# A change to a kernel

A Trainium2 kernel in raw Bass for eight cores. Each change is traced through the code before it is run; then its result is given, and at the end why.

## The inputs

From the reference program:

~~~python
kernel_name = 'mk_adaln_ffn_d2_seqx_r4_e9cbd0'
~~~

The reference program's inputs, by name, type and shape, before any split over the cores:

~~~text
x: float32 [64, 64, 1024]
cond_128: float32 [64, 128]
fside_S_0: float32 [64]
L0_cond_W0: float32 [128, 128]
L0_cond_b0: float32 [128]
L0_cond_W1: float32 [128, 128]
L0_cond_b1: float32 [128]
L0_cond_W2: float32 [128, 8]
L0_cond_b2: float32 [8]
L0_cond_weight: float32 [8, 64, 64, 1]
L0_cond_bias_k: float32 [8, 64]
L0_ffn_A: float32 [64, 16, 1024]
L0_ffn_B: float32 [64, 1024, 16]
L0_ffn_Wr: float32 [64, 1024]
L1_cond_weight: float32 [64, 16, 9]
L1_cond_c_weight: float32 [64, 128]
L1_ffn_qw: int32 [1024, 1024]
L1_ffn_sw: float32 []
L1_ffn_bias: float32 [1024]
~~~

## The kernel

This version passes the check below. Parts that the changes do not touch are left out, as marked.

~~~python
import numpy as np
import concourse.bass as bass
from concourse import mybir
from contextlib import ExitStack
NCORES = 8
def adaln_ffn_core(nc, x, xa, mlp, rowvec, mixk, wr, a1, an, b, q, conv_taps, sw, bias, out):
    f32, f32r, bf16, i32 = mybir.dt.float32, mybir.dt.float32r, mybir.dt.bfloat16, mybir.dt.int32
    ALU, ACT, AX = mybir.AluOpType, mybir.ActivationFunctionType, mybir.AxisListType
    P = 128
    T, _, L = x.shape
    NG, CG = 4, 16
    C = NG * CG
    BT = P // C
    NB = BT * T
    NK = rowvec.shape[1] - C - P - T
    ROWS = T * P
    E = HID = P
    LC = L // P
    KX = wr.shape[1] // LC
    JC = an.shape[0]
    R = JC * P // KX
    D = NO = L
    HALF = 512
    KH = JC // 2
    SCALING = 32.0 / R
    LOWEST = -3.4028234663852886e38
    PH = P // CG
    M = L // PH
    PAD = 4
    NQ = 2
    OG = C // NG
    assert M == P and PH * OG == P and BT == 2 and NB * C == ROWS == HALF and D == 2 * HALF and JC * P == 2 * HALF
    EMB, W0, B0, W1, B1, W2 = 0, NB, NB + HID, NB + HID + 1, NB + 2 * HID + 1, NB + 2 * HID + 2
    B2, FSIDE, SEL, OF = 0, NK, NK + C, NK + C + P
    WK = 0
    CW = WK + C * NK
    OWN = CW + C
    DIAG = OWN + BT
    BIAS_K = DIAG + NK
    BIAS_OWN = BIAS_K + P
    MIXK = BIAS_OWN + NK
    with ExitStack() as ctx:
        base = -(-nc.sbuf_base // 64) * 64
        SIZE = {f32: 4, f32r: 4, i32: 4, bf16: 2}
        free = [base]
        def sb(name, shape, dt=f32, at=free):
            size = SIZE[dt]
            for n in shape[1:]:
                size *= n
            here = at[0]
            at[0] += -(-size // 32) * 32
            return nc.alloc_sbuf_tensor_at(name, shape, dt, offset=here)
# ... lines 53 to 55 left out
        NRAW = 4
# ... lines 57 to 79 left out
        NLATE = 3
        early_at = [b_hi_end - NLATE * D * 4]
        early2_at = [b_lo_end - NLATE * D * 2]
# ... lines 83 to 114 left out
        wr_parts = sb("wr_parts", [P, LC, 2 * KX], f32r, xb_at)
        wr_raw = sb("wr_raw", [P, LC, KX], f32, xb_at)
# ... lines 117 to 121 left out
        bias_hi = sb("bias_hi", [P, T, P], f32r, stage_at)
        ones_r = sb("ones_r", [P, P], f32r, stage_at)
        assert stage_at[0] <= stage_end
        mlp_sb = sb("mlp_sb", [P, NB + 2 * HID + 2 + NK], f32, early_at)
        mixk_sb = sb("mixk_sb", [P, MIXK], f32, early_at)
        rowvec_sb = sb("rowvec_sb", [NB, NK + C + P + T], f32, early_at)
        h_mlp = sb("h_mlp", [HID, 2, NB], f32, early_at)
        ones = sb("ones", [P, P], f32, early_at)
        l_max = sb("l_max", [NB, 1], f32, early_at)
# ... lines 131 to 133 left out
        l_of = sb("l_of", [NB, T, NK], f32, early_at)
# ... lines 135 to 138 left out
        rsw = sb("rsw", [P, KX], f32, early_at)
# ... lines 140 to 148 left out
        e_inv = sb("e_inv", [P, T], f32, early2_at)
        gates = sb("gates", [P, T, P // KX, KX], f32, early2_at)
        ctx_own = sb("ctx_own", [NB, C], f32, early2_at)
        filler = sb("filler", [P, HALF], bf16, early2_at)
        assert early2_at[0] <= b_lo_end
        s_cut = prod[:, 0, :, :].rearrange("p c k -> p (c k)")[:, 0:T * KX].rearrange("p (t k) -> p t k", k=KX)
        s_rest = prod[:, 1, :, :].rearrange("p c k -> p (c k)")[:, 0:T * KX].rearrange("p (t k) -> p t k", k=KX)
        s_exp = prod[:, 0, :, :].rearrange("p c k -> p (c k)")[:, T * KX:2 * T * KX].rearrange("p (t k) -> p t k", k=KX)
        ctx_rows = nc.dram_tensor("ctx_rows", [NB, C], f32, kind="Internal").ap()
        x1_phases = nc.dram_tensor("x1_phases", [T, PH, P, M], f32, kind="Internal").ap()
        ps = ctx.enter_context(nc.psum_tensor("ps", [P, 8, HALF], f32))
        P0 = (0, 1, 2, 3)
        SC_T, SMALL, AGG_B = 4, 5, 7
        MLP, LOGITS, ATT, CTX = 0, 2 * NB, 2 * NB + NK, 2 * NB + (1 + T) * NK
        P1 = (6, 7, 0, 4)
        SC, RSW, G_T = 0, T * KX, 1
        MIX = ((2, 3, 4, 5), (6, 7, 0, 1), (6, 7, 0, 1), (6, 7, 0, 1))
        X1 = ((2, 3), (4, 5), (2, 3), (2, 3))
        X1_USER = (None, None, 0, 2)
        Z = (4, 6)
        Y = (0, 1)
        YCUT = [((0, HALF), (HALF, HALF))] * T
        def sem(name):
            return ctx.enter_context(nc.semaphore(name))
        mlp_in, rowvec_in, mixk_in = sem("mlp_in"), sem("rowvec_in"), sem("mixk_in")
        x_in = [sem(f"x_in{t}") for t in range(T)]
        wr_in, taps_in, bias_in = sem("wr_in"), sem("taps_in"), sem("bias_in")
        raw_in = [sem(f"raw_in{i}") for i in range(len(slots))]
        zeroed, consts, filler_sb = sem("zeroed"), sem("consts"), sem("filler_sb")
        hid_ps, hid_sb, logits_ps, att_ps = sem("hid_ps"), sem("hid_sb"), sem("logits_ps"), sem("att_ps")
        soft, soft_exp, l_of_sb, att_sb, att_own_sb = sem("soft"), sem("soft_exp"), sem("l_of_sb"), sem("att_sb"), sem("att_own_sb")
# ... lines 180 to 186 left out
        ctx_ps, ctx_sb, ctx_out, ctx_in = sem("ctx_ps"), sem("ctx_sb"), sem("ctx_out"), sem("ctx_in")
        b_own_step = sem("b_own_step")
        wr_hi_sb, wr_lo_sb, rsw_sb, rs_sb = sem("wr_hi_sb"), sem("wr_lo_sb"), sem("rsw_sb"), sem("rs_sb")
# ... lines 190 to 204 left out
        LOADS = [(("xa", 0), 4), (("xa", 1), 5), (("xa", 2), 6), (("xa", 3), 7), (("xa", 4), 8), (("xa", 5), 9),
# ... lines 206 to 211 left out
        ORDER = [load for load, _ in LOADS]
        SLOT = dict(LOADS)
        SOURCE = {"xa": xa, "a1": a1, "an": an, "b": b, "q": q}
        def users(which, n):
            place = ORDER.index((which, n))
            return [load for load in ORDER[:place] if SLOT[load] == SLOT[which, n]]
        def raw_of(which, n):
            return slots[SLOT[which, n]]
        def raw_arrived(which, n):
            return raw_in[SLOT[which, n]], 16 * (len(users(which, n)) + 1)
        def upper(plane):
            return plane.bitcast(bf16).rearrange("p (n two) -> p n two", two=2)[:, :, 1]
        def a_lo_of(c):
            return a_lo[:, c, :]
        def a1_raw(c):
            return raw_of("a1", c // 2)[:, c % 2 * HALF:(c % 2 + 1) * HALF]
        def pair(t, half):
            at = MIX[t][2 * half]
            return ps[:, at:at + 2, :].rearrange("p k n -> p (k n)").rearrange("p (c u n) -> p c u n", u=2, n=P)
        block = ctx.enter_context(nc.Block())
        @block.sync
        def _(sp):
            def raw_free(which, n):
                if which == "xa":
                    sp.wait_ge(x_lo_sb, n + 1)
                    sp.wait_ge(a0_lo_sb, n + 1)
                elif which == "a1":
                    sp.wait_ge(a1_lo_sb, 2 * n + 2)
                elif which == "an":
                    sp.wait_ge(rs_sb, n + 1)
                elif which == "b":
                    sp.wait_ge(b_lo_sb, n + 1)
                else:
                    sp.wait_ge(q_sb, n + 1)
            def load(which, n):
                if users(which, n):
                    raw_free(*users(which, n)[-1])
                slot = SLOT[which, n]
                dst = slots[slot][:, :]
                sp.dma_start(dst.bitcast(i32) if which == "q" else dst, SOURCE[which][n, :, :]).then_inc(raw_in[slot], 16)
            sp.dma_start(mlp_sb[:, :], mlp).then_inc(mlp_in, 16)
            load("xa", 0)
            sp.dma_start(rowvec_sb[:, :], rowvec).then_inc(rowvec_in, 16)
            load("xa", 1)
            load("xa", 2)
            sp.dma_start(mixk_sb[:, :], mixk).then_inc(mixk_in, 16)
            load("xa", 3)
            load("xa", 4)
            sp.dma_start(wr_raw[:, :, :].rearrange("p c k -> p (c k)"), wr).then_inc(wr_in, 16)
            for c in range(5, LC):
                load("xa", c)
# ... lines 263 to 266 left out
            for n in range(3):
                load("b", n)
            sp.wait_ge(ctx_sb, 1)
            sp.dma_start(ctx_rows, ctx_own[:, :]).then_inc(ctx_out, 16)
            for n in range(4, JC):
                load("an", n)
# ... lines 273 to 276 left out
            sp.dma_start(xb[:, 0, :], x[0, :, :]).then_inc(x_in[0], 16)
            sp.wait_ge(rsw_sb, 1)
            sp.wait_ge(agg_b_ps, 1)
            sp.dma_start(xb[:, 1, :], x[1, :, :]).then_inc(x_in[1], 16)
# ... lines 281 to 283 left out
            load("b", 7)
            sp.wait_ge(gates_sb, 1 + P // KX)
            sp.dma_start(xb[:, 3, :], x[3, :, :]).then_inc(x_in[3], 16)
            sp.dma_start(taps_raw[:, :, :, :].rearrange("p q g n -> p (q g n)"), conv_taps).then_inc(taps_in, 16)
            sp.dma_start(sw_bc[:, :], sw.broadcast_to([P, 1])).then_inc(bias_in, 16)
            sp.dma_start(bias_bc[:, :], bias.broadcast_to([P, NO])).then_inc(bias_in, 16)
            sp.dma_start(ctx_bc[:, :], ctx_rows.rearrange("(one b) o -> one (b o)", one=1)
                         .broadcast_to([P, NB * C])).then_inc(ctx_in, 16)
            for n in range(LC):
                load("q", n)
            def to_runs(t):
                sp.wait_ge(x1_ph_sb, 2 * (t + 1))
                sp.dma_start(x1_phases[t].rearrange("h r m -> r h m"), x1_ph[:, :, :]).then_inc(x1_phases_in[t], 16)
                if t == 0:
                    sp.wait_ge(runs_zeroed, 2)
                else:
                    sp.wait_ge(runs_lo_sb, BT * t)
                sp.wait_ge(x1_phases_in[t], 16)
                for lo, m0 in ((0, 1), (PAD, 0)):
                    sp.dma_start(runs[lo * CG:(lo + PAD) * CG, :, m0:m0 + M],
                                 x1_phases[t, PAD - lo:2 * PAD - lo, :, :].rearrange("h (c a) m -> (h c) a m", c=CG)).then_inc(runs_in[t], 16)
            def store(t):
                for h in range(2):
                    sp.wait_ge(y_sb, 2 * t + h + 1)
                    hs = slice(h * HALF, (h + 1) * HALF)
                    sp.dma_start(out[t, :, hs], xb[:, t, hs]).then_inc(y_out, 16)
# ... lines 310 to 315 left out
        def _(pool):
            pool.memset(ident[:, :], 0.0).then_inc(zeroed, 1)
            pool.wait_ge(zeroed, 1)
            pool.affine_select(out=ident[:, :], in_=ident[:, :], compare_op=ALU.not_equal, fill=1.0,
                               base=0, pattern=[[-1, P]], channel_multiplier=1).then_inc(consts, 1)
            pool.memset(ones[:, :], 1.0).then_inc(consts, 1)
            def add_bias(t):
                pool.wait_ge(x1_sb, 2 * (t + 1))
                pool.tensor_tensor(xb[:, t, :], xb[:, t, :], bias_bc[:, :], ALU.add).then_inc(x1_bias, 1)
            pool.wait_ge(mixk_in, 16)
            pool.wait_ge(att_own_sb, 2)
            pool.tensor_tensor(bias_terms[:, :, :], mixk_sb[:, BIAS_K:BIAS_K + P].unsqueeze(1).broadcast_to([P, T, P]),
                               att_own[:, :].unsqueeze(2).broadcast_to([P, T, P]), ALU.mult).then_inc(bias_terms_sb, 1)
            pool.wait_ge(bias_in, 32)
            for t in range(T):
                add_bias(t)
        @block.scalar
        def _(act):
            act.wait_ge(consts, 1)
            act.activation(warm[:, :], ident[:, 0:1], ACT.Gelu)
            act.wait_ge(mlp_in, 16)
            for n, at in enumerate((B0, B1)):
                act.wait_ge(hid_ps, n + 1)
                act.activation(h_mlp[:, n, :], ps[:, SMALL, MLP + n * NB:MLP + (n + 1) * NB], ACT.Gelu,
                               bias=mlp_sb[:, at:at + 1]).then_inc(hid_sb, 1)
            def xa_lead(c):
                act.wait_ge(*raw_arrived("xa", c))
                act.activation(x_hi[:, c, :], raw_of("xa", c)[:, 0:ROWS], ACT.Copy).then_inc(x_hi_sb, 1)
                if c >= 1:
                    act.activation(a_hi[:, c, :], raw_of("xa", c)[:, ROWS:ROWS + HALF], ACT.Copy).then_inc(a0_hi_sb, 1)
            def a_lead(c):
                if c < LC - 1:
                    act.wait_ge(step_ps, c + 1)
                else:
                    act.wait_ge(p_ps, T)
                act.wait_ge(*raw_arrived("a1", c // 2))
                act.activation(a_hi[:, c, :], a1_raw(c), ACT.Copy).then_inc(a1_hi_sb, 1)
            def row_sum(n):
                act.wait_ge(*raw_arrived("an", n))
                act.activation(raw_of("an", n)[:, :], raw_of("an", n)[:, :], ACT.Copy,
                               accum_out=rs_t[:, n:n + 1]).then_inc(rs_sb, 1)
            def p_lead(half, t):
                act.wait_ge(p_ps, T * half + t + 1)
                act.activation(p_hi[:, t, half * HALF:(half + 1) * HALF], ps[:, (P0, P1)[half][t], :],
                               ACT.Copy).then_inc(p_hi_sb, 1)
            def agg_lead(t):
                act.wait_ge(agg_w_sb, t + 1)
                act.activation(agg_hl[:, t, 0, :], agg_w[:, t, :], ACT.Copy).then_inc(agg_hi_sb, 1)
            def b_lead(n):
                act.wait_ge(*raw_arrived("b", n))
                if n == 0:
                    act.wait_ge(a1_lo_sb, LC)
                elif n <= 4:
                    act.wait_ge(rs_sb, n)
                if n >= JC - NLATE:
                    act.wait_ge(sc_ps, 1)
                act.activation(b_hi[:, n, :], raw_of("b", n)[:, :], ACT.Copy).then_inc(b_hi_sb, 1)
            def q_float(n):
                act.wait_ge(*raw_arrived("q", n))
                act.activation(q_hi[:, n, :], raw_of("q", n)[:, :].bitcast(i32), ACT.Copy).then_inc(q_sb, 1)
            def hg_lead(t, half):
                act.wait_ge(hg_sb, 2 * t + half + 1)
                act.activation(hg_hi[:, half * KH:(half + 1) * KH, t * P:(t + 1) * P], stage[:, half, :, :],
                               ACT.Copy).then_inc(hg_hi_sb, 1)
            def runs_lead(t):
                act.wait_ge(runs_in[t], 32)
                if t >= 1:
                    act.wait_ge(conv_ps, BT * t)
                for bt in range(BT):
                    gs = slice(bt * NG, (bt + 1) * NG)
                    act.activation(runs_hi[:, gs, :], runs[:, gs, :], ACT.Copy).then_inc(runs_hi_sb, 1)
            def z_lead(t):
                act.wait_ge(z_sb, BT * (t + 1))
                if t >= 2:
                    act.wait_ge(y_ps, 2 * (t - 1))
                for h in range(2):
                    hs = slice(h * PH // 2, (h + 1) * PH // 2)
                    act.activation(z_hi[t % 2][:, hs, :], z[:, hs, :], ACT.Copy).then_inc(z_hi_sb, 1)
            xa_lead(0)
            xa_lead(1)
            act.activation(warm[:, :], ident[:, 0:1], ACT.Exp)
            xa_lead(2)
            xa_lead(3)
            act.wait_ge(soft, 3)
            act.activation(l_exp[:, :], l_exp[:, :], ACT.Exp, accum_out=l_sum[:, :]).then_inc(soft_exp, 1)
            xa_lead(4)
            act.wait_ge(wr_in, 16)
            act.activation(wr_parts[:, :, 0:KX], wr_raw[:, :, :], ACT.Copy).then_inc(wr_hi_sb, 1)
            xa_lead(5)
            xa_lead(6)
            xa_lead(7)
            act.wait_ge(consts, 2)
            act.activation(ones_r[:, :], ones[:, :], ACT.Copy).then_inc(ones_r_sb, 1)
            a_lead(0)
            a_lead(1)
            a_lead(2)
            act.wait_ge(bias_terms_sb, 1)
            act.activation(bias_hi[:, :, :], bias_terms[:, :, :], ACT.Copy).then_inc(bias_hi_sb, 1)
            agg_lead(0)
            a_lead(3)
# ... lines 416 to 420 left out
            act.wait_ge(sc_t_ps, 1)
            act.activation(sc_t[:, :], ps[:, SC_T, :], ACT.Copy).then_inc(sc_t_sb, 1)
            a_lead(6)
            agg_lead(2)
# ... lines 425 to 431 left out
            act.wait_ge(agg_b_ps, 1)
            act.activation(agg_b[:, :, :].rearrange("p t n -> p (t n)"), ps[:, AGG_B, :], ACT.Copy).then_inc(agg_b_sb, 1)
            row_sum(3)
            b_lead(0)
# ... lines 436 to 478 left out
        def _(dve):
            dve.memset(filler[:, :], 1.0).then_inc(filler_sb, 1)
            def xa_rest(c):
                dve.wait_ge(x_hi_sb, c + 1)
                dve.tensor_tensor(x_lo[:, c, :], raw_of("xa", c)[:, 0:ROWS], x_hi[:, c, :].bitcast(f32),
                                  ALU.subtract).then_inc(x_lo_sb, 1)
                if c == 0:
                    dve.wait_ge(a0_first_sb, 1)
                else:
                    dve.wait_ge(a0_hi_sb, c)
                dve.tensor_tensor(a_lo_of(c), raw_of("xa", c)[:, ROWS:ROWS + HALF], a_hi[:, c, :].bitcast(f32),
                                  ALU.subtract).then_inc(a0_lo_sb, 1)
            def a_rest(c):
                dve.wait_ge(a1_hi_sb, c + 1)
                dve.tensor_tensor(a_lo_of(c), a1_raw(c), a_hi[:, c, :].bitcast(f32), ALU.subtract).then_inc(a1_lo_sb, 1)
            def mix_terms(t):
                kernels = mixk_sb[:, WK:WK + C * NK].rearrange("p (o k) -> p o k", k=NK)
                dve.tensor_tensor(prod[:, t % 2, :, :], kernels, att[:, t, :].unsqueeze(1).broadcast_to([P, C, NK]),
                                  ALU.mult).then_inc(mix_step, 1)
            def mix_sum(t):
                dve.wait_ge(mix_step, 2 * t + 1)
                dve.tensor_reduce(agg_sum[:, t % 2, :], prod[:, t % 2, :, :], AX.X, ALU.add).then_inc(mix_step, 1)
                dve.wait_ge(mix_step, 2 * t + 2)
                dve.tensor_tensor(agg_w[:, t, :].rearrange("p (c b g) -> p c b g", b=BT, g=NG),
                                  agg_sum[:, t % 2, :].rearrange("p (c g) -> p c g", g=NG).unsqueeze(2).broadcast_to([P, CG, BT, NG]),
                                  mixk_sb[:, OWN:OWN + BT].unsqueeze(1).unsqueeze(3).broadcast_to([P, CG, BT, NG]),
                                  ALU.mult).then_inc(agg_w_sb, 1)
            def agg_rest(t):
                dve.wait_ge(agg_hi_sb, t + 1)
                dve.tensor_tensor(agg_hl[:, t, 1, :], agg_w[:, t, :], agg_hl[:, t, 0, :].bitcast(f32),
                                  ALU.subtract).then_inc(agg_lo_sb, 1)
            def p_rest(half, t):
                ks = slice(half * HALF, (half + 1) * HALF)
                dve.wait_ge(p_hi_sb, T * half + t + 1)
                dve.tensor_tensor(p_lo[:, t, ks], ps[:, (P0, P1)[half][t], :], p_hi[:, t, ks].bitcast(f32),
                                  ALU.subtract).then_inc(p_lo_sb, 1)
# ... lines 515 to 528 left out
            def gated(t):
                ts = slice(t * P, (t + 1) * P)
                for half in range(2):
                    dve.wait_ge(h_sum, 2 * t + half + 1)
                    dve.tensor_tensor(stage[:, half, :, :], stage[:, half, :, :],
                                      g_t[:, ts].unsqueeze(1).broadcast_to([P, KH, P]), ALU.mult).then_inc(hg_sb, 1)
            def hg_rest(t):
                for half in range(2):
                    cs, ts = slice(half * KH, (half + 1) * KH), slice(t * P, (t + 1) * P)
                    dve.wait_ge(hg_hi_sb, 2 * t + half + 1)
                    dve.tensor_tensor(hg_lo[:, cs, ts], stage[:, half, :, :], hg_hi[:, cs, ts].bitcast(f32),
                                      ALU.subtract).then_inc(hg_lo_sb, 1)
            def b_rest(n):
                dve.wait_ge(b_hi_sb, n + 1)
                if n == JC - NLATE:
                    dve.wait_ge(g_t_ps, 1)
                dve.tensor_tensor(b_lo[:, n, :], raw_of("b", n)[:, :], b_hi[:, n, :].bitcast(f32),
                                  ALU.subtract).then_inc(b_lo_sb, 1)
            def x1_half(t, h):
                xs = xb[:, t, h * HALF:(h + 1) * HALF]
                dve.wait_ge(x1_ps, 2 * t + h + 1)
                dve.wait_ge(x_in[t], 16)
                if t >= 1 and h == 0:
                    dve.wait_ge(x1_phases_in[t - 1], 16)
                dve.scalar_tensor_tensor(out=x1_ph[:, :, h * HALF // PH:(h + 1) * HALF // PH].rearrange("p h m -> p m h"),
                                         in0=ps[:, X1[t][h], :].rearrange("p (m h) -> p m h", h=PH), scalar=SCALING,
                                         in1=xs.rearrange("p (m h) -> p m h", h=PH),
                                         op0=ALU.mult, op1=ALU.add).then_inc(x1_ph_sb, 1)
                dve.scalar_tensor_tensor(out=xs, in0=ps[:, X1[t][h], :], scalar=SCALING, in1=xs,
                                         op0=ALU.mult, op1=ALU.add).then_inc(x1_sb, 1)
            def runs_rest(t):
                for bt in range(BT):
                    gs = slice(bt * NG, (bt + 1) * NG)
                    dve.wait_ge(runs_hi_sb, BT * t + bt + 1)
                    dve.tensor_tensor(runs_lo[:, gs, :], runs[:, gs, :], runs_hi[:, gs, :].bitcast(f32),
                                      ALU.subtract).then_inc(runs_lo_sb, 1)
            def z_sum(t):
                for bt in range(BT):
# ... lines 567 to 573 left out
                    if t >= 1 and bt == 0:
                        dve.wait_ge(z_lo_sb, 2 * t)
                    dve.tensor_tensor(zs, parts[:, 0, :, :, :], add, ALU.add).then_inc(z_step, 1)
                    dve.wait_ge(z_step, n + 1)
                    dve.tensor_tensor(zs, parts[:, 1, :, :, :], zs, ALU.add).then_inc(z_sb, 1)
            def z_rest(t):
                for h in range(2):
                    hs = slice(h * PH // 2, (h + 1) * PH // 2)
                    dve.wait_ge(z_hi_sb, 2 * t + h + 1)
                    dve.tensor_tensor(z_lo[t % 2][:, hs, :], z[:, hs, :], z_hi[t % 2][:, hs, :].bitcast(f32),
                                      ALU.subtract).then_inc(z_lo_sb, 1)
            def result(t):
                dve.wait_ge(x1_bias, t + 1)
                for h in range(2):
                    xs = xb[:, t, h * HALF:(h + 1) * HALF]
                    dve.wait_ge(y_ps, 2 * t + h + 1)
                    dve.scalar_tensor_tensor(out=xs, in0=ps[:, Y[h], :], scalar=sw_bc[:, 0:1], in1=xs,
                                             op0=ALU.mult, op1=ALU.add).then_inc(y_sb, 1)
            dve.wait_ge(*raw_arrived("xa", 0))
            dve.tensor_copy(a_hi[:, 0, :], raw_of("xa", 0)[:, ROWS:ROWS + HALF]).then_inc(a0_first_sb, 1)
            xa_rest(0)
            dve.wait_ge(rowvec_in, 16)
            dve.wait_ge(logits_ps, 1)
            dve.tensor_tensor(l_exp[:, :], ps[0:NB, SMALL, LOGITS:LOGITS + NK], rowvec_sb[:, B2:B2 + NK], ALU.add).then_inc(soft, 1)
            dve.wait_ge(soft, 1)
            dve.tensor_reduce(l_max[:, :], l_exp[:, :], AX.X, ALU.max).then_inc(soft, 1)
            dve.wait_ge(soft, 2)
            dve.tensor_scalar(out=l_exp[:, :], in0=l_exp[:, :], scalar1=l_max[:, 0:1], scalar2=None,
                              op0=ALU.subtract).then_inc(soft, 1)
            xa_rest(1)
            xa_rest(2)
            xa_rest(3)
            dve.wait_ge(soft_exp, 1)
            dve.reciprocal(l_inv[:, :], l_sum[:, :]).then_inc(soft, 1)
            dve.wait_ge(soft, 4)
            dve.scalar_tensor_tensor(out=l_of[:, :, :], in0=l_exp[:, :].unsqueeze(1).broadcast_to([NB, T, NK]), scalar=l_inv[:, 0:1],
                                     in1=rowvec_sb[:, OF:OF + T].unsqueeze(2).broadcast_to([NB, T, NK]),
                                     op0=ALU.mult, op1=ALU.mult).then_inc(l_of_sb, 1)
            xa_rest(4)
            dve.wait_ge(wr_in, 16)
            dve.tensor_reduce(rsw[:, :], wr_raw[:, :, :].rearrange("p c k -> p k c"), AX.X, ALU.add).then_inc(rsw_sb, 1)
            dve.wait_ge(att_ps, 1)
            dve.tensor_copy(att[:, :, :], ps[:, SMALL, ATT:ATT + T * NK].rearrange("p (t k) -> p t k", k=NK)).then_inc(att_sb, 1)
            dve.wait_ge(mixk_in, 16)
            dve.wait_ge(att_sb, 1)
            dve.tensor_tensor(att_diag[:, :, :], att[:, :, :],
                              mixk_sb[:, DIAG:DIAG + NK].unsqueeze(1).broadcast_to([P, T, NK]), ALU.mult).then_inc(att_own_sb, 1)
            dve.tensor_tensor(b_own_terms[:, :, :], att[:, :, :],
                              mixk_sb[:, BIAS_OWN:BIAS_OWN + NK].unsqueeze(1).broadcast_to([P, T, NK]), ALU.mult).then_inc(b_own_step, 1)
            xa_rest(5)
            dve.wait_ge(att_own_sb, 1)
            dve.tensor_reduce(att_own[:, :], att_diag[:, :, :], AX.X, ALU.add).then_inc(att_own_sb, 1)
            dve.wait_ge(b_own_step, 1)
            dve.tensor_reduce(b_own[:, :], b_own_terms[:, :, :], AX.X, ALU.add).then_inc(b_own_step, 1)
            dve.wait_ge(wr_hi_sb, 1)
            dve.tensor_tensor(wr_parts[:, :, KX:2 * KX], wr_raw[:, :, :], wr_parts[:, :, 0:KX].bitcast(f32),
                              ALU.subtract).then_inc(wr_lo_sb, 1)
            dve.wait_ge(ctx_ps, 1)
            dve.tensor_tensor(ctx_own[:, :], ps[0:NB, SMALL, CTX:CTX + C], rowvec_sb[:, FSIDE:FSIDE + C], ALU.add).then_inc(ctx_sb, 1)
            xa_rest(6)
            mix_terms(0)
            xa_rest(7)
            mix_sum(0)
            mix_terms(1)
            a_rest(0)
            a_rest(1)
            agg_rest(0)
            mix_sum(1)
# ... lines 642 to 648 left out
            dve.wait_ge(bias_hi_sb, 1)
            dve.tensor_tensor(bias_lo[:, :, :], bias_terms[:, :, :], bias_hi[:, :, :].bitcast(f32), ALU.subtract).then_inc(bias_lo_sb, 1)
            mix_sum(3)
            a_rest(5)
            agg_rest(2)
            a_rest(6)
            dve.wait_ge(s_pre_ps, 1)
            dve.tensor_reduce(s_pre[:, :, :], ps[:, SC_T, :].rearrange("p (t u k) -> p t k u", u=2, k=KX), AX.X, ALU.add).then_inc(s_pre_sb, 1)
            a_rest(7)
            p_rest(0, 0)
# ... lines 659 to 665 left out
            dve.wait_ge(sc_ps, 1)
            dve.tensor_copy(rsw_all[:, :], ps[:, SMALL, RSW:RSW + KX]).then_inc(b_own_step, 1)
            dve.wait_ge(b_own_step, 3)
            for t in range(T):
# ... lines 670 to 724 left out
            dve.tensor_tensor(taps[:, :, :, 1, :], taps_raw[:, :, :, :], taps[:, :, :, 0, :].bitcast(f32),
                              ALU.subtract).then_inc(taps_lo_sb, 1)
            dve.wait_ge(taps_lo_sb, 1)
            dve.memset(runs[0:PAD * CG, :, 0:1], 0.0).then_inc(runs_zeroed, 1)
# ... lines 729 to 758 left out
        def _(pe):
            def keep_clock(n):
                for _ in range(n):
                    pe.matmul(ps[:, P1[0], :], filler[:, 0:P], filler[:, :], start=True, stop=True)
            def hidden_part(bank, c, t, part, first, final):
                w, v = (x_hi, x_lo, x_hi)[part], (a_hi[:, c, :], upper(a_hi[:, c, :]), a_lo_of(c))[part]
                w = w[:, c, t * P:(t + 1) * P]
                if part >= 1:
                    w = upper(w)
                return pe.matmul(ps[:, bank, :], w, v,
                                 start=(first and part == 0), stop=(final and part == 2))
            def step(c):
                steps(range(c, c + 1))
            def steps(chunks):
                for part, c in ((part, c) for part in range(3) for c in chunks):
                    if part == 0:
                        pe.wait_ge(x_hi_sb, c + 1)
                        if c == 0:
                            pe.wait_ge(a0_first_sb, 1)
                        else:
                            pe.wait_ge(a0_hi_sb, c)
                    elif part == 1:
                        pe.wait_ge(x_lo_sb, c + 1)
                    else:
                        pe.wait_ge(a0_lo_sb, c + 1)
                    for t in range(T):
                        last = hidden_part(P0[t], c, t, part, c == 0, c == LC - 1)
                        if c == LC - 1 and part == 2:
                            last.then_inc(p_ps, 1)
                    if c < LC - 1 and part == 2:
                        last.then_inc(step_ps, 1)
            def quarter_leads(t):
                for c in range(LC):
                    if t == 0:
                        pe.wait_ge(a1_hi_sb, c + 1)
                    hidden_part(P1[t], c, t, 0, c == 0, False)
            def quarter_rests(t):
                for c in range(LC):
                    if t == 0:
                        pe.wait_ge(a1_lo_sb, c + 1)
                    hidden_part(P1[t], c, t, 1, False, False)
                    last = hidden_part(P1[t], c, t, 2, False, c == LC - 1)
                last.then_inc(p_ps, 1)
            def scores_t(c):
                for part, v in enumerate((x_hi, x_lo)):
                    last = pe.matmul(ps[:, SC_T, :], wr_parts[:, c, :], v[:, c, :],
                                     start=(c == 0 and part == 0), stop=(c == LC - 1 and part == 1))
                if c == LC - 1:
                    last.then_inc(sc_t_ps, 1)
            def mixed(t):
                for odd in range(2):
                    at = odd * 2 * P
                    for n in range(odd, JC, 2):
                        pe.matmul(ps[:, MIX[t][n // 2], at:at + 2 * P], p_hi[:, t, n * P:(n + 1) * P],
                                  agg_hl[:, t, :, :].rearrange("p u n -> p (u n)"), start=True, stop=False)
                    for n in range(odd, JC, 2):
                        last = pe.matmul(ps[:, MIX[t][n // 2], at:at + P], p_lo[:, t, n * P:(n + 1) * P], upper(agg_hl[:, t, 0, :]),
                                         start=False, stop=True)
                        if odd == 1:
                            last.then_inc(h_ps, 1)
            def project_part(t, part, h, c):
                ts, hs = slice(t * P, (t + 1) * P), slice(h * HALF, (h + 1) * HALF)
                w = (hg_hi[:, c, ts], upper(hg_lo[:, c, ts]), upper(hg_hi[:, c, ts]))[part]
                v = (b_hi[:, c, hs], upper(b_hi[:, c, hs]), b_lo[:, c, hs])[part]
                return pe.matmul(ps[:, X1[t][h], :], w, v, start=(part == 0 and c == 0), stop=(part == 2 and c == JC - 1))
            def project_leads(t):
                for h in range(2):
                    if t >= 2:
                        pe.wait_ge(x1_sb, 2 * X1_USER[t] + h + 1)
                    for c in range(JC):
                        if h == 0 and c % KH == 0:
                            pe.wait_ge(hg_hi_sb, 2 * t + c // KH + 1)
                        if h == 0 and t == 0:
                            pe.wait_ge(b_hi_sb, c + 1)
                        project_part(t, 0, h, c)
            def project_rests(t):
                pe.wait_ge(hg_lo_sb, 2 * t + 2)
                for h in range(2):
                    for c in range(JC):
                        if h == 0 and t == 0:
                            pe.wait_ge(b_lo_sb, c + 1)
                        project_part(t, 1, h, c)
                        last = project_part(t, 2, h, c)
                    last.then_inc(x1_ps, 1)
# ... lines 843 to 878 left out
                                         start=False, stop=(c == LC - 1))
                    last.then_inc(y_ps, 1)
            pe.wait_ge(filler_sb, 1)
            keep_clock(5)
            pe.wait_ge(mlp_in, 16)
            pe.matmul(ps[:, SMALL, MLP:MLP + NB], mlp_sb[:, W0:W0 + HID], mlp_sb[:, EMB:EMB + NB], start=True, stop=True).then_inc(hid_ps, 1)
            keep_clock(1)
            pe.wait_ge(hid_sb, 1)
            pe.matmul(ps[:, SMALL, MLP + NB:MLP + 2 * NB], mlp_sb[:, W1:W1 + HID], h_mlp[:, 0, :], start=True, stop=True).then_inc(hid_ps, 1)
            keep_clock(2)
            pe.wait_ge(hid_sb, 2)
            pe.matmul(ps[0:NB, SMALL, LOGITS:LOGITS + NK], h_mlp[:, 1, :], mlp_sb[:, W2:W2 + NK], start=True, stop=True).then_inc(logits_ps, 1)
            keep_clock(4)
            step(0)
            step(1)
            steps(range(2, 4))
            pe.wait_ge(mixk_in, 16)
            pe.matmul(ps[0:NB, SMALL, CTX:CTX + C], mlp_sb[:, EMB:EMB + NB], mixk_sb[:, CW:CW + C], start=True, stop=True).then_inc(ctx_ps, 1)
            pe.wait_ge(rowvec_in, 16)
            pe.wait_ge(l_of_sb, 1)
            pe.matmul(ps[:, SMALL, ATT:ATT + T * NK], rowvec_sb[:, SEL:SEL + P], l_of[:, :, :].rearrange("p t k -> p (t k)"),
                      start=True, stop=True).then_inc(att_ps, 1)
            steps(range(4, 6))
            pe.wait_ge(wr_lo_sb, 1)
            for c in range(4):
                scores_t(c)
            step(6)
            for c in range(4, LC):
                pe.wait_ge(x_lo_sb, c + 1)
                scores_t(c)
# ... lines 909 to 918 left out
            pe.matmul(ps[:, AGG_B, :], ones_r[:, :], bias_lo[:, :, :].rearrange("p t n -> p (t n)"),
                      start=False, stop=True).then_inc(agg_b_ps, 1)
            quarter_leads(0)
            quarter_rests(0)
# ... lines 923 to 925 left out
            pe.wait_ge(att_sb, 1)
            pe.wait_ge(ctx_sb, 1)
            pe.wait_ge(rsw_sb, 1)
            pe.wait_ge(s_pre_sb, 1)
            pe.wait_ge(agg_w_sb, T)
# ... lines 931 to 942 left out
            quarter_rests(2)
            pe.wait_ge(gates_sb, 1 + P // KX)
            for t in range(T):
                last = pe.transpose(ps[:, G_T, t * P:(t + 1) * P], gates[:, t, :, :].rearrange("p u k -> p (u k)"), ident[:, :])
# ... lines 947 to 978 left out
def kernel(x, cond_128, fside_S_0, L0_cond_W0, L0_cond_b0, L0_cond_W1, L0_cond_b1, L0_cond_W2, L0_cond_b2,
# ... lines 980 to 983 left out
    P = 128
    x = np.asarray(x)
    batches, C, L = x.shape
    NB = batches // NCORES
    T = NB * C // P
    LC = L // P
    cond = np.asarray(cond_128)
    A, B, Wr, q = np.asarray(L0_ffn_A), np.asarray(L0_ffn_B), np.asarray(L0_ffn_Wr), np.asarray(L1_ffn_qw)
    KX, R, D = A.shape
    JC = KX * R // P
    NK = L0_cond_bias_k.shape[0]
    HALF = JC * P // 2
    an = A.transpose(1, 0, 2).reshape(JC * P, L)
    at = an.reshape(2, HALF, LC, P).transpose(0, 2, 3, 1)
    a1 = at[1].reshape(LC // 2, 2, P, HALF).transpose(0, 2, 1, 3).reshape(LC // 2, P, 2 * HALF)
    b = B.transpose(2, 0, 1).reshape(JC, P, D)
    wr = Wr.reshape(KX, LC, P).transpose(2, 1, 0).reshape(P, LC * KX)
    PH = L // P
    qt = q.reshape(q.shape[0], P, PH).transpose(2, 1, 0)
    w = np.asarray(L1_cond_weight)
    CO, CG, TAPS = w.shape
    NG, BT = C // CG, P // C
# ... lines 1006 to 1017 left out
    mixk = np.concatenate([wk, np.asarray(L1_cond_c_weight).T, own.reshape(P, BT), diag.reshape(P, NK),
                           bias_rows.reshape(P, P), bias_own], 1)
# ... lines 1020 to 1024 left out
        of[t, :, t] = 1
    rowvec = np.concatenate([np.tile(np.asarray(L0_cond_b2), (NB, 1)), np.tile(np.asarray(fside_S_0), (NB, 1)),
                             sel.reshape(NB, P), of.reshape(NB, T)], 1)
    padded = np.zeros((CO, CG, PH - 1 + 2 * PH), w.dtype)
    padded[:, :, PH - 1:PH - 1 + TAPS] = w
    p, s, h = np.arange(PH)[:, None, None], np.arange(2)[None, :, None], np.arange(PH)[None, None, :]
    bands = padded[:, :, s * PH + p - h + PH - 1].reshape(NG, CO // NG, CG, PH, 2, PH)
    bands = bands.transpose(3, 2, 4, 0, 5, 1).reshape(P, 2 * NG * P)
    shared = {"rowvec": rowvec, "mixk": mixk, "wr": wr, "a1": a1, "an": an.reshape(JC, P, L), "b": b, "q": qt,
              "conv_taps": bands, "sw": np.asarray(L1_ffn_sw).reshape(1, 1), "bias": np.asarray(L1_ffn_bias)[None, :]}
    shared = {name: np.ascontiguousarray(v) for name, v in shared.items()}
    inputs = []
    for core in range(NCORES):
        mine = slice(core * NB, (core + 1) * NB)
        mlp = np.concatenate([cond[mine].T, np.asarray(L0_cond_W0), np.asarray(L0_cond_b0)[:, None],
                              np.asarray(L0_cond_W1), np.asarray(L0_cond_b1)[:, None], np.asarray(L0_cond_W2)], 1)
        rows = x[mine].reshape(T, BT, NG, CG, L).transpose(0, 3, 1, 2, 4).reshape(T * P, L)
        xa = np.concatenate([rows.T.reshape(LC, P, T * P), at[0]], 2)
        inputs.append({"x": np.ascontiguousarray(rows.reshape(T, P, L)), "xa": np.ascontiguousarray(xa),
                       "mlp": np.ascontiguousarray(mlp), **shared})
    nc = bacc.Bacc("TRN2", target_bir_lowering=False)
    aps = {name: nc.dram_tensor(name, v.shape, mybir.dt.from_np(v.dtype), kind="ExternalInput").ap()
           for name, v in inputs[0].items()}
    out = nc.dram_tensor("out", (T, P, L), mybir.dt.float32, kind="ExternalOutput").ap()
    adaln_ffn_core(nc, out=out, **aps)
# ... lines 1050 to 1052 left out
~~~

## The check

Each version is built for the chip and then run in the instruction-level simulator with its race detector on. The run must end, and the outputs must be finite and agree with the reference within bounds. A version can fail by a data race, a semaphore race, a deadlock, NaN or inf, wrong values, a read of memory that it has not written, or a refusal by the build. The simulator fills memory that was never written with NaN and refuses most reads of bytes that still belong to an earlier tile.

## Change 1, to the kernel above

~~~diff
--- before.py
+++ after.py
@@ -3,7 +3,7 @@
 from concourse import mybir
 from contextlib import ExitStack
 NCORES = 8
-def adaln_ffn_core(nc, x, xa, mlp, rowvec, mixk, wr, a1, an, b, q, conv_taps, sw, bias, out):
+def adaln_ffn_core(nc, x, xa, params, wr, a1, an, b, q, conv_taps, sw, bias, out):
     f32, f32r, bf16, i32 = mybir.dt.float32, mybir.dt.float32r, mybir.dt.bfloat16, mybir.dt.int32
     ALU, ACT, AX = mybir.AluOpType, mybir.ActivationFunctionType, mybir.AxisListType
     P = 128
@@ -12,7 +12,7 @@
     C = NG * CG
     BT = P // C
     NB = BT * T
-    NK = rowvec.shape[1] - C - P - T
+    NK = (params.shape[1] - (NB + 2 * P + 2) - (C + BT + P) - (C + P + T)) // (C + 4)
     ROWS = T * P
     E = HID = P
     LC = L // P
@@ -39,6 +39,7 @@
     BIAS_K = DIAG + NK
     BIAS_OWN = BIAS_K + P
     MIXK = BIAS_OWN + NK
+    MLPK = W2 + NK
     with ExitStack() as ctx:
         base = -(-nc.sbuf_base // 64) * 64
         SIZE = {f32: 4, f32r: 4, i32: 4, bf16: 2}
@@ -122,9 +123,10 @@
         bias_hi = sb("bias_hi", [P, T, P], f32r, stage_at)
         ones_r = sb("ones_r", [P, P], f32r, stage_at)
         assert stage_at[0] <= stage_end
-        mlp_sb = sb("mlp_sb", [P, NB + 2 * HID + 2 + NK], f32, early_at)
-        mixk_sb = sb("mixk_sb", [P, MIXK], f32, early_at)
-        rowvec_sb = sb("rowvec_sb", [NB, NK + C + P + T], f32, early_at)
+        params_sb = sb("params_sb", [P, params.shape[1]], f32, early_at)
+        mlp_sb = params_sb[:, 0:MLPK]
+        mixk_sb = params_sb[:, MLPK:MLPK + MIXK]
+        rowvec_sb = params_sb[0:NB, MLPK + MIXK:]
         h_mlp = sb("h_mlp", [HID, 2, NB], f32, early_at)
         ones = sb("ones", [P, P], f32, early_at)
         l_max = sb("l_max", [NB, 1], f32, early_at)
@@ -149,7 +151,7 @@
         e_inv = sb("e_inv", [P, T], f32, early2_at)
         gates = sb("gates", [P, T, P // KX, KX], f32, early2_at)
         ctx_own = sb("ctx_own", [NB, C], f32, early2_at)
-        filler = sb("filler", [P, HALF], bf16, early2_at)
+        filler = sb("filler", [P, P], bf16, early2_at)
         assert early2_at[0] <= b_lo_end
         s_cut = prod[:, 0, :, :].rearrange("p c k -> p (c k)")[:, 0:T * KX].rearrange("p (t k) -> p t k", k=KX)
         s_rest = prod[:, 1, :, :].rearrange("p c k -> p (c k)")[:, 0:T * KX].rearrange("p (t k) -> p t k", k=KX)
@@ -170,7 +172,7 @@
         YCUT = [((0, HALF), (HALF, HALF))] * T
         def sem(name):
             return ctx.enter_context(nc.semaphore(name))
-        mlp_in, rowvec_in, mixk_in = sem("mlp_in"), sem("rowvec_in"), sem("mixk_in")
+        params_in = sem("params_in")
         x_in = [sem(f"x_in{t}") for t in range(T)]
         wr_in, taps_in, bias_in = sem("wr_in"), sem("taps_in"), sem("bias_in")
         raw_in = [sem(f"raw_in{i}") for i in range(len(slots))]
@@ -249,13 +251,11 @@
                 slot = SLOT[which, n]
                 dst = slots[slot][:, :]
                 sp.dma_start(dst.bitcast(i32) if which == "q" else dst, SOURCE[which][n, :, :]).then_inc(raw_in[slot], 16)
-            sp.dma_start(mlp_sb[:, :], mlp).then_inc(mlp_in, 16)
             load("xa", 0)
-            sp.dma_start(rowvec_sb[:, :], rowvec).then_inc(rowvec_in, 16)
             load("xa", 1)
             load("xa", 2)
-            sp.dma_start(mixk_sb[:, :], mixk).then_inc(mixk_in, 16)
             load("xa", 3)
+            sp.dma_start(params_sb[:, :], params).then_inc(params_in, 16)
             load("xa", 4)
             sp.dma_start(wr_raw[:, :, :].rearrange("p c k -> p (c k)"), wr).then_inc(wr_in, 16)
             for c in range(5, LC):
@@ -322,7 +322,7 @@
             def add_bias(t):
                 pool.wait_ge(x1_sb, 2 * (t + 1))
                 pool.tensor_tensor(xb[:, t, :], xb[:, t, :], bias_bc[:, :], ALU.add).then_inc(x1_bias, 1)
-            pool.wait_ge(mixk_in, 16)
+            pool.wait_ge(params_in, 16)
             pool.wait_ge(att_own_sb, 2)
             pool.tensor_tensor(bias_terms[:, :, :], mixk_sb[:, BIAS_K:BIAS_K + P].unsqueeze(1).broadcast_to([P, T, P]),
                                att_own[:, :].unsqueeze(2).broadcast_to([P, T, P]), ALU.mult).then_inc(bias_terms_sb, 1)
@@ -333,8 +333,8 @@
         def _(act):
             act.wait_ge(consts, 1)
             act.activation(warm[:, :], ident[:, 0:1], ACT.Gelu)
-            act.wait_ge(mlp_in, 16)
-            for n, at in enumerate((B0, B1)):
+            def gelu(n):
+                at = (B0, B1)[n]
                 act.wait_ge(hid_ps, n + 1)
                 act.activation(h_mlp[:, n, :], ps[:, SMALL, MLP + n * NB:MLP + (n + 1) * NB], ACT.Gelu,
                                bias=mlp_sb[:, at:at + 1]).then_inc(hid_sb, 1)
@@ -391,18 +391,18 @@
                 for h in range(2):
                     hs = slice(h * PH // 2, (h + 1) * PH // 2)
                     act.activation(z_hi[t % 2][:, hs, :], z[:, hs, :], ACT.Copy).then_inc(z_hi_sb, 1)
-            xa_lead(0)
-            xa_lead(1)
+            for c in range(5):
+                xa_lead(c)
+            act.wait_ge(params_in, 16)
+            gelu(0)
+            xa_lead(5)
+            act.wait_ge(wr_in, 16)
+            act.activation(wr_parts[:, :, 0:KX], wr_raw[:, :, :], ACT.Copy).then_inc(wr_hi_sb, 1)
+            gelu(1)
+            xa_lead(6)
             act.activation(warm[:, :], ident[:, 0:1], ACT.Exp)
-            xa_lead(2)
-            xa_lead(3)
             act.wait_ge(soft, 3)
             act.activation(l_exp[:, :], l_exp[:, :], ACT.Exp, accum_out=l_sum[:, :]).then_inc(soft_exp, 1)
-            xa_lead(4)
-            act.wait_ge(wr_in, 16)
-            act.activation(wr_parts[:, :, 0:KX], wr_raw[:, :, :], ACT.Copy).then_inc(wr_hi_sb, 1)
-            xa_lead(5)
-            xa_lead(6)
             xa_lead(7)
             act.wait_ge(consts, 2)
             act.activation(ones_r[:, :], ones[:, :], ACT.Copy).then_inc(ones_r_sb, 1)
@@ -591,8 +591,15 @@
                                              op0=ALU.mult, op1=ALU.add).then_inc(y_sb, 1)
             dve.wait_ge(*raw_arrived("xa", 0))
             dve.tensor_copy(a_hi[:, 0, :], raw_of("xa", 0)[:, ROWS:ROWS + HALF]).then_inc(a0_first_sb, 1)
-            xa_rest(0)
-            dve.wait_ge(rowvec_in, 16)
+            for c in range(6):
+                xa_rest(c)
+            dve.wait_ge(wr_hi_sb, 1)
+            dve.tensor_tensor(wr_parts[:, :, KX:2 * KX], wr_raw[:, :, :], wr_parts[:, :, 0:KX].bitcast(f32),
+                              ALU.subtract).then_inc(wr_lo_sb, 1)
+            dve.wait_ge(wr_in, 16)
+            dve.tensor_reduce(rsw[:, :], wr_raw[:, :, :].rearrange("p c k -> p k c"), AX.X, ALU.add).then_inc(rsw_sb, 1)
+            xa_rest(6)
+            dve.wait_ge(params_in, 16)
             dve.wait_ge(logits_ps, 1)
             dve.tensor_tensor(l_exp[:, :], ps[0:NB, SMALL, LOGITS:LOGITS + NK], rowvec_sb[:, B2:B2 + NK], ALU.add).then_inc(soft, 1)
             dve.wait_ge(soft, 1)
@@ -600,42 +607,30 @@
             dve.wait_ge(soft, 2)
             dve.tensor_scalar(out=l_exp[:, :], in0=l_exp[:, :], scalar1=l_max[:, 0:1], scalar2=None,
                               op0=ALU.subtract).then_inc(soft, 1)
-            xa_rest(1)
-            xa_rest(2)
-            xa_rest(3)
             dve.wait_ge(soft_exp, 1)
             dve.reciprocal(l_inv[:, :], l_sum[:, :]).then_inc(soft, 1)
             dve.wait_ge(soft, 4)
             dve.scalar_tensor_tensor(out=l_of[:, :, :], in0=l_exp[:, :].unsqueeze(1).broadcast_to([NB, T, NK]), scalar=l_inv[:, 0:1],
                                      in1=rowvec_sb[:, OF:OF + T].unsqueeze(2).broadcast_to([NB, T, NK]),
                                      op0=ALU.mult, op1=ALU.mult).then_inc(l_of_sb, 1)
-            xa_rest(4)
-            dve.wait_ge(wr_in, 16)
-            dve.tensor_reduce(rsw[:, :], wr_raw[:, :, :].rearrange("p c k -> p k c"), AX.X, ALU.add).then_inc(rsw_sb, 1)
+            xa_rest(7)
             dve.wait_ge(att_ps, 1)
             dve.tensor_copy(att[:, :, :], ps[:, SMALL, ATT:ATT + T * NK].rearrange("p (t k) -> p t k", k=NK)).then_inc(att_sb, 1)
-            dve.wait_ge(mixk_in, 16)
             dve.wait_ge(att_sb, 1)
             dve.tensor_tensor(att_diag[:, :, :], att[:, :, :],
                               mixk_sb[:, DIAG:DIAG + NK].unsqueeze(1).broadcast_to([P, T, NK]), ALU.mult).then_inc(att_own_sb, 1)
             dve.tensor_tensor(b_own_terms[:, :, :], att[:, :, :],
                               mixk_sb[:, BIAS_OWN:BIAS_OWN + NK].unsqueeze(1).broadcast_to([P, T, NK]), ALU.mult).then_inc(b_own_step, 1)
-            xa_rest(5)
             dve.wait_ge(att_own_sb, 1)
             dve.tensor_reduce(att_own[:, :], att_diag[:, :, :], AX.X, ALU.add).then_inc(att_own_sb, 1)
             dve.wait_ge(b_own_step, 1)
             dve.tensor_reduce(b_own[:, :], b_own_terms[:, :, :], AX.X, ALU.add).then_inc(b_own_step, 1)
-            dve.wait_ge(wr_hi_sb, 1)
-            dve.tensor_tensor(wr_parts[:, :, KX:2 * KX], wr_raw[:, :, :], wr_parts[:, :, 0:KX].bitcast(f32),
-                              ALU.subtract).then_inc(wr_lo_sb, 1)
             dve.wait_ge(ctx_ps, 1)
             dve.tensor_tensor(ctx_own[:, :], ps[0:NB, SMALL, CTX:CTX + C], rowvec_sb[:, FSIDE:FSIDE + C], ALU.add).then_inc(ctx_sb, 1)
-            xa_rest(6)
             mix_terms(0)
-            xa_rest(7)
+            a_rest(0)
             mix_sum(0)
             mix_terms(1)
-            a_rest(0)
             a_rest(1)
             agg_rest(0)
             mix_sum(1)
@@ -759,7 +754,7 @@
         def _(pe):
             def keep_clock(n):
                 for _ in range(n):
-                    pe.matmul(ps[:, P1[0], :], filler[:, 0:P], filler[:, :], start=True, stop=True)
+                    pe.matmul(ps[:, P1[0], :], filler[:, :], filler[:, :].unsqueeze(1).broadcast_to([P, T, P]), start=True, stop=True)
             def hidden_part(bank, c, t, part, first, final):
                 w, v = (x_hi, x_lo, x_hi)[part], (a_hi[:, c, :], upper(a_hi[:, c, :]), a_lo_of(c))[part]
                 w = w[:, c, t * P:(t + 1) * P]
@@ -879,29 +874,26 @@
                                          start=False, stop=(c == LC - 1))
                     last.then_inc(y_ps, 1)
             pe.wait_ge(filler_sb, 1)
-            keep_clock(5)
-            pe.wait_ge(mlp_in, 16)
+            keep_clock(12)
+            step(0)
+            step(1)
+            step(2)
+            step(3)
+            pe.wait_ge(params_in, 16)
             pe.matmul(ps[:, SMALL, MLP:MLP + NB], mlp_sb[:, W0:W0 + HID], mlp_sb[:, EMB:EMB + NB], start=True, stop=True).then_inc(hid_ps, 1)
-            keep_clock(1)
+            step(4)
             pe.wait_ge(hid_sb, 1)
             pe.matmul(ps[:, SMALL, MLP + NB:MLP + 2 * NB], mlp_sb[:, W1:W1 + HID], h_mlp[:, 0, :], start=True, stop=True).then_inc(hid_ps, 1)
-            keep_clock(2)
+            step(5)
             pe.wait_ge(hid_sb, 2)
             pe.matmul(ps[0:NB, SMALL, LOGITS:LOGITS + NK], h_mlp[:, 1, :], mlp_sb[:, W2:W2 + NK], start=True, stop=True).then_inc(logits_ps, 1)
-            keep_clock(4)
-            step(0)
-            step(1)
-            steps(range(2, 4))
-            pe.wait_ge(mixk_in, 16)
-            pe.matmul(ps[0:NB, SMALL, CTX:CTX + C], mlp_sb[:, EMB:EMB + NB], mixk_sb[:, CW:CW + C], start=True, stop=True).then_inc(ctx_ps, 1)
-            pe.wait_ge(rowvec_in, 16)
-            pe.wait_ge(l_of_sb, 1)
-            pe.matmul(ps[:, SMALL, ATT:ATT + T * NK], rowvec_sb[:, SEL:SEL + P], l_of[:, :, :].rearrange("p t k -> p (t k)"),
-                      start=True, stop=True).then_inc(att_ps, 1)
-            steps(range(4, 6))
             pe.wait_ge(wr_lo_sb, 1)
             for c in range(4):
                 scores_t(c)
+            pe.wait_ge(l_of_sb, 1)
+            pe.matmul(ps[0:NB, SMALL, CTX:CTX + C], mlp_sb[:, EMB:EMB + NB], mixk_sb[:, CW:CW + C], start=True, stop=True).then_inc(ctx_ps, 1)
+            pe.matmul(ps[:, SMALL, ATT:ATT + T * NK], rowvec_sb[:, SEL:SEL + P], l_of[:, :, :].rearrange("p t k -> p (t k)"),
+                      start=True, stop=True).then_inc(att_ps, 1)
             step(6)
             for c in range(4, LC):
                 pe.wait_ge(x_lo_sb, c + 1)
@@ -1025,12 +1017,13 @@
         of[t, :, t] = 1
     rowvec = np.concatenate([np.tile(np.asarray(L0_cond_b2), (NB, 1)), np.tile(np.asarray(fside_S_0), (NB, 1)),
                              sel.reshape(NB, P), of.reshape(NB, T)], 1)
+    rowvec = np.concatenate([rowvec, np.zeros((P - NB, rowvec.shape[1]), np.float32)], 0)
     padded = np.zeros((CO, CG, PH - 1 + 2 * PH), w.dtype)
     padded[:, :, PH - 1:PH - 1 + TAPS] = w
     p, s, h = np.arange(PH)[:, None, None], np.arange(2)[None, :, None], np.arange(PH)[None, None, :]
     bands = padded[:, :, s * PH + p - h + PH - 1].reshape(NG, CO // NG, CG, PH, 2, PH)
     bands = bands.transpose(3, 2, 4, 0, 5, 1).reshape(P, 2 * NG * P)
-    shared = {"rowvec": rowvec, "mixk": mixk, "wr": wr, "a1": a1, "an": an.reshape(JC, P, L), "b": b, "q": qt,
+    shared = {"wr": wr, "a1": a1, "an": an.reshape(JC, P, L), "b": b, "q": qt,
               "conv_taps": bands, "sw": np.asarray(L1_ffn_sw).reshape(1, 1), "bias": np.asarray(L1_ffn_bias)[None, :]}
     shared = {name: np.ascontiguousarray(v) for name, v in shared.items()}
     inputs = []
@@ -1041,7 +1034,7 @@
         rows = x[mine].reshape(T, BT, NG, CG, L).transpose(0, 3, 1, 2, 4).reshape(T * P, L)
         xa = np.concatenate([rows.T.reshape(LC, P, T * P), at[0]], 2)
         inputs.append({"x": np.ascontiguousarray(rows.reshape(T, P, L)), "xa": np.ascontiguousarray(xa),
-                       "mlp": np.ascontiguousarray(mlp), **shared})
+                       "params": np.ascontiguousarray(np.concatenate([mlp, mixk, rowvec], 1)), **shared})
     nc = bacc.Bacc("TRN2", target_bir_lowering=False)
     aps = {name: nc.dram_tensor(name, v.shape, mybir.dt.from_np(v.dtype), kind="ExternalInput").ap()
            for name, v in inputs[0].items()}
~~~

### Trace

1. The hunks in order.
   - Signature: `mlp`, `rowvec`, `mixk` become `params`. `NK` is derived from its width, and `MLPK = W2 + NK` is new.
   - SBUF: one `params_sb` in the `early_at` area, with three views.
   - `filler` shrinks to `[P, P]` bf16.
   - Semaphores: `params_in` replaces three.
   - SP: one load between xa 3 and xa 4.
   - Pool: waits on `params_in`.
   - ACT: `gelu(n)` becomes a function; the two Gelus, `wr_hi` and the Exp move among the `xa_lead` calls.
   - DVE: `xa_rest(0..5)` first, then `wr_lo`, `rsw`, `xa_rest(6)`, softmax, `xa_rest(7)`, att and ctx work. `a_rest(0)` moves before `mix_sum(0)`.
   - PE: the `keep_clock` operand becomes a broadcast, with 12 matmuls. Steps 0..5 surround the MLP matmuls. CTX and ATT (bank 5) follow the first scores.
   - Host: `rowvec` padded to 128 rows; `params` concatenated.

2. Is `NK` recovered exactly? With P=128, C=64, T=4, BT=2, NB=8, mlp has 8+256+2+NK = 266+NK columns. mixk has 64NK+64+2+NK+128+NK = 66NK+194. rowvec has NK+64+128+4 = NK+196. The total is 68NK+656. The formula subtracts 266, 194 and 196, then divides by `C + 4` = 68, giving NK with no remainder.

3. Do the views match the host layout? The host concatenates `[mlp, mixk, rowvec]`. The views are `0:MLPK`, `MLPK:MLPK + MIXK`, and `MLPK + MIXK:` on rows `0:NB`. `MLPK` = W2+NK = 266+NK. rowvec has NB rows and `np.zeros((P - NB, ...))` adds 120, so all three have 128 rows. Every byte of `params_sb` is loaded. All reads of `rowvec_sb` start at partition 0, so the quadrant of DVE operands is unchanged. Dict keys x, xa, params, wr, a1, an, b, q, conv_taps, sw, bias equal the parameter names.

4. Space: three row lengths rounded separately to 32 bytes never take less than their sum rounded once. A tensor of NB partitions took the same bytes per partition. The early area does not grow, and `filler` falls from 1024 to 256 bytes. The closing assertions can only become easier.

5. Who waits for `params_in`? PE waits before the first MLP matmul, so its later `mixk_sb[:, CW:...]` and `rowvec_sb[:, SEL:...]` reads are covered. ACT waits before `gelu(0)`. DVE waits before the `rowvec_sb[:, B2:...]` add, ahead of all mixk reads. Pool waits before `bias_terms`. The DMA adds 16 and each wait asks for 16, with no other increment. The removed waits all named removed semaphores.

6. Could the new order deadlock? First trip: ACT `xa_lead(0..4)` depends only on loads, and nothing precedes `params` on SP except loads 0..3. DVE `xa_rest(0..3)` follows. PE steps 0..3 need `x_lo_sb` and `a0_lo_sb` at 4, which those give. Then `hid_ps`=1 releases `gelu(0)`.
   Middle: PE `step(4)` needs `xa_rest(4)`, available since `xa_lead(4)` precedes `gelu(0)`. Next, `hid_sb`≥1 and `hid_ps`=2. ACT meanwhile does `xa_lead(5)`, `wr_hi`, then `gelu(1)`. PE `step(5)` needs `xa_rest(5)`, which DVE issues before its `wr_hi_sb` wait. `hid_sb`=2 allows the logits.
   Last: DVE does `wr_lo`, `rsw`, `xa_rest(6)`. `xa_lead(6)` precedes ACT's `soft` ≥ 3 wait, so no circle forms. DVE takes `logits_ps`, raises `soft` to 1, 2, 3. ACT's Exp gives `soft_exp`, DVE raises `soft` to 4 and `l_of_sb` to 1. `xa_lead(7)` runs after the Exp and frees `xa_rest(7)`; DVE's `att_ps` wait is met by PE without step 7. The slots of xa 6 and 7 are in lines left out; if either reuses a slot, its release is a DVE `xa_rest` of an earlier chunk, issued without blocking on the MLP for chunks 0..4.

7. Does `a_rest(0)` before `mix_sum(0)` block? It needs `a1_hi_sb` ≥ 1 from `a_lead(0)`, which needs `step_ps` ≥ 1 and a1 data. On ACT, `a_lead(0..2)` precedes `bias_hi` and `agg_lead(0)`, so nothing there waits for `mix_sum(0)`. The overwrite of `a_lo` chunk 0 is still behind `step_ps`=1, the last part of step 0.

8. Bank 5 accesses. `gelu(0)` reads after `hid_ps`=1 and PE writes bank 5 again after `hid_sb` ≥ 1. `gelu(1)` reads are followed by `hid_sb` ≥ 2 before logits. DVE reads logits after `logits_ps`. PE's next write, CTX, sits behind `l_of_sb` ≥ 1, which follows that read. Is CTX still writing when DVE reads ATT? DVE waits `att_ps`; the Trainium skill's "TensorE: Matmul & The Clock Gate" states that matmuls complete in program order, so CTX is finished. `start=True` on ATT clears bits, not CTX's data, as "PSUM — Partial Sum Buffer" states, and nothing accumulates there. PE's later writes to bank 5 follow its `att_sb` and `ctx_sb` waits. The other banks used meanwhile are 0..3, 4, 6 and 7.

9. Same-engine dependencies on DVE. Removing the `xa_rest` calls between producer and consumer leaves: `soft` 1, 2 and 4, `att_sb` 1, `att_own_sb` 1 and `b_own_step` 1, each waited explicitly. `soft_exp` covers `l_exp` and `l_sum`. `mix_sum(0)` still waits `mix_step` 1.

10. `wr_raw` and `wr_parts`. `wr_lo` reads after `wr_hi_sb`, itself behind `wr_in`. `rsw` waits `wr_in`. KX is 64 (128 score columns), and `wr_parts` and `wr_raw` share the `xb` area. Reload of `xb[:, 1, :]` waits `rsw_sb`, now raised after `wr_lo` was issued. PE also waits `wr_lo_sb` before the scores, and its `agg_b_ps` increment follows them in program order, so SP's `agg_b_ps` wait covers `wr_lo` too. The waits ahead of `xb[:, 0, :]` are left out. Scores 0..3 have `x_hi`/`x_lo` ready from steps 0..3; chunks 4..7 wait `x_lo_sb`.

11. Reuse of the early area by `b_hi` 5..7: `b_lead` waits `sc_ps`, which PE raises after waiting `att_sb`, `ctx_sb`, `rsw_sb`, `s_pre_sb`, `agg_w_sb` = 4. PE's own reads precede it, ACT's Gelus precede by queue and by `hid_sb`. Pool's mixk read leads through `bias_terms_sb` and `bias_hi` to `agg_b_ps`. DVE's `mixk` BIAS_OWN read feeds `b_own` before `ctx_sb` with a wait on `b_own_step`. All the single tensor's readers are covered.

12. Is the `keep_clock` operand legal? `filler[:, :].unsqueeze(1).broadcast_to([P, T, P])` is 4×128 = 512 moving elements with a zero step, and the output is 512 fp32, one bank. Stationary is 128 columns of bf16. `filler_sb` orders the memset of the whole tile. Later dims are plain steps along a partition. The output is 2-D against a 3-D operand; the Trainium skill does not say whether a builder compares ranks, only element counts matter to the hardware pattern. A small doubt remains. Bank 6 is overwritten later by `quarter_leads(0)` with `start=True`.

13. Weighing. No cycle, missing wait or bank overlap came out. The riskiest new access is CTX and ATT in bank 5, closed by `pe.wait_ge(l_of_sb, 1)` and in-order matmul completion. The residual doubts are the rank of the broadcast operand and the omitted slot map. The forecast is that it passes.

Verdict before the run: it passes the check (chance of passing: 87 in 100).

### Result

The version passed the check. It also gave the right result on a Trainium2 chip.

## Why change 1 passed

A near version failed with a data race:

~~~text
PsumBankConflict: PSUM bank conflict (core 0): DVE READ(ps) and the earlier PE WRITE(ps) both use PSUM bank 5, partitions 0-31, and nothing orders them: the earlier instruction is PE instruction #88 and engine DVE is only synchronized with PE instructions through #87.
Prior Instruction I-1005 :  PE Matmult out=[dt.float32@ps_set+2616:[[4096, 8], [1, 64]]] in=[dt.float32@params_sb_104_set+786:[[1200, 128], [1, 64]], dt.float32@params_sb_104_set:[[1200, 128], [1, 8]]] start_tensor_calc=True stop_tensor_calc=True tile_size=(128, 32) tile_position=(0, 0)  update:S[ctx_ps]++1
[cut]
~~~

From that version to this one:

~~~diff
--- before.py
+++ after.py
@@ -608,6 +608,4 @@
             dve.tensor_scalar(out=l_exp[:, :], in0=l_exp[:, :], scalar1=l_max[:, 0:1], scalar2=None,
                               op0=ALU.subtract).then_inc(soft, 1)
-            dve.wait_ge(ctx_ps, 1)
-            dve.tensor_tensor(ctx_own[:, :], ps[0:NB, SMALL, CTX:CTX + C], rowvec_sb[:, FSIDE:FSIDE + C], ALU.add).then_inc(ctx_sb, 1)
             dve.wait_ge(soft_exp, 1)
             dve.reciprocal(l_inv[:, :], l_sum[:, :]).then_inc(soft, 1)
@@ -628,4 +626,6 @@
             dve.wait_ge(b_own_step, 1)
             dve.tensor_reduce(b_own[:, :], b_own_terms[:, :, :], AX.X, ALU.add).then_inc(b_own_step, 1)
+            dve.wait_ge(ctx_ps, 1)
+            dve.tensor_tensor(ctx_own[:, :], ps[0:NB, SMALL, CTX:CTX + C], rowvec_sb[:, FSIDE:FSIDE + C], ALU.add).then_inc(ctx_sb, 1)
             mix_terms(0)
             a_rest(0)
@@ -888,9 +888,9 @@
             pe.wait_ge(hid_sb, 2)
             pe.matmul(ps[0:NB, SMALL, LOGITS:LOGITS + NK], h_mlp[:, 1, :], mlp_sb[:, W2:W2 + NK], start=True, stop=True).then_inc(logits_ps, 1)
-            pe.matmul(ps[0:NB, SMALL, CTX:CTX + C], mlp_sb[:, EMB:EMB + NB], mixk_sb[:, CW:CW + C], start=True, stop=True).then_inc(ctx_ps, 1)
             pe.wait_ge(wr_lo_sb, 1)
             for c in range(4):
                 scores_t(c)
             pe.wait_ge(l_of_sb, 1)
+            pe.matmul(ps[0:NB, SMALL, CTX:CTX + C], mlp_sb[:, EMB:EMB + NB], mixk_sb[:, CW:CW + C], start=True, stop=True).then_inc(ctx_ps, 1)
             pe.matmul(ps[:, SMALL, ATT:ATT + T * NK], rowvec_sb[:, SEL:SEL + P], l_of[:, :, :].rearrange("p t k -> p (t k)"),
                       start=True, stop=True).then_inc(att_ps, 1)
~~~

Bank 5 (`SMALL`) is the place most easily broken. DVE reads the logits from it behind `dve.wait_ge(logits_ps, 1)`, and PE then writes CTX into other columns of the same bank on the same partitions. "PSUM — Partial Sum Buffer" gives the rule: two engines must be kept apart by bank and quadrant, so disjoint columns do not help.

The line that orders them is `pe.wait_ge(l_of_sb, 1)` before CTX. DVE raises `l_of_sb` only after `soft` reaches 4, and the logits read supplied the first of those counts.

In the near version CTX directly followed the logits matmul. The message names PE #88, with output offset 2616 = 5·512 + 56, the CTX column, and update `ctx_ps`. DVE was ordered only through #87. Counted from one, the 12 `keep_clock` matmuls, 72 of steps 0..5 and three MLP matmuls make 87, so #87 is the logits matmul. The unnamed read is the logits read, since DVE's CTX and ATT reads stand behind `ctx_ps`, which #88 itself raises.

Moving CTX behind `l_of_sb` also required moving DVE's CTX read. Left before the `l_of` work, `dve.wait_ge(ctx_ps, 1)` would close a cycle with PE (not run). In its new place it follows DVE's `att_ps` wait, so both CTX and ATT are complete: PE completes matmuls in program order.

The trace in hindsight. Step 8 decided it: it placed CTX behind `l_of_sb` and that behind the logits read, which is the pair the near version left unordered, and it closed CTX's write against DVE's ATT read by in-order matmul completion. It did not spell out ATT's write against DVE's CTX read, which DVE's earlier `att_ps` wait orders. Step 2's total gives 1200 at NK = 8, matching the row length in the message. Step 6 leaves the slots of xa 6 and 7 to unprinted lines. The increment of `sc_ps` that step 11 relies on is in unprinted lines, and step 8's later bank 5 writes are partly there too. Step 12's doubt about the broadcast operand's rank is settled: the build accepted it and the chip run was right.

To carry over. When small matmuls sharing one PSUM bank are reordered on PE, check for each write that PE has waited on a semaphore raised after the other engine's last read of that bank, whatever the columns, and that the wait does not close a cycle with that engine's own waits.
